# A change to a kernel

A Trainium2 kernel in Tile. Each change is traced through the code before it is run; then its result is given, and at the end why.

## The inputs

The reference program's inputs, by name, type and shape:

~~~text
L0_attn_hidden_states: float32 [8, 256, 128]
L0_attn_Wq: float32 [256, 128]
L0_attn_Wk: float32 [256, 128]
L0_attn_Wv: float32 [1024, 128]
L0_attn_Wo: float32 [128, 1024]
L0_attn_g_weight: float32 [64]
L0_ffn_gate_w: float32 [2, 128]
L0_ffn_w1: float32 [2, 128, 512]
L0_ffn_b1: float32 [2, 512]
L0_ffn_w2: float32 [2, 512, 128]
L0_ffn_b2: float32 [2, 128]
L0_ffn_sw1: float32 [128, 512]
L0_ffn_sb1: float32 [512]
L0_ffn_sw2: float32 [512, 128]
L0_ffn_sb2: float32 [128]
L1_attn_W_qkv: float32 [128, 384]
L1_attn_W_o: float32 [128, 128]
L1_ffn_Wg: float32 [8, 128]
L1_ffn_W1: float32 [8, 256, 128]
L1_ffn_W2: float32 [8, 256, 128]
L1_ffn_W3: float32 [8, 128, 256]
~~~

## The kernel

This version passes the check below. Parts that the changes do not touch are left out, as marked.

~~~python
import math
from contextlib import ExitStack
import numpy as np
import concourse.bass as bass
import concourse.tile as tile
from concourse import mybir
from concourse.masks import make_identity
from concourse._compat import with_exitstack
F32 = mybir.dt.float32
BF16 = mybir.dt.bfloat16
I32 = mybir.dt.int32
AF = mybir.ActivationFunctionType
ALU = mybir.AluOpType
AX = mybir.AxisListType
P = 128
B, T, D = 8, 256, 128
NT = B * T // P
TG = 4
NG = NT // TG
GW = TG * P
NH = 16
FD = 16
HD = 64
DH = 8
HID = 512
E, F = 8, 256
NFC = E * F // P
SN = 2 * TG + E - 1
SW = D + 2
SC = 3 * P
NEG = -1e30
LN_EPS = 1e-5
RMS_EPS = 1e-5
HEADS = [8 * f + 2 * i + j for f in range(2) for j in range(2) for i in range(4)]
# ... lines 35 to 83 left out
):
    nc = tc.nc
    early = ExitStack()
    dram = ctx.enter_context(tc.tile_pool(name="dram", bufs=1, space=bass.MemoryType.DRAM))
    cpool = ctx.enter_context(tc.tile_pool(name="const", bufs=1))
    xpool = ctx.enter_context(tc.tile_pool(name="x", bufs=6))
    gpool = ctx.enter_context(tc.tile_pool(name="group", bufs=2))
    hpool = ctx.enter_context(tc.tile_pool(name="hidden", bufs=4))
    spool = ctx.enter_context(tc.tile_pool(name="stat", bufs=4))
    first = ExitStack()
    w0pool = first.enter_context(tc.tile_pool(name="first", bufs=1, side="right"))
    layer0 = ExitStack()
    wpool = layer0.enter_context(tc.tile_pool(name="work", bufs=3))
    lpool = layer0.enter_context(tc.tile_pool(name="layer0", bufs=2))
    ps_a = early.enter_context(tc.tile_pool(name="ps_a", bufs=2, space=bass.MemoryType.PSUM))
    ps_m = early.enter_context(tc.tile_pool(name="ps_m", bufs=2, space=bass.MemoryType.PSUM))
    def m_bank(name):
        return ps_m.tile([P, 512], F32, tag="m", name=name)
    turns = [m_bank, m_bank]
    def bank(name):
        f = turns.pop(0)
        turns.append(f)
        return f(name)
    def load(src, cols, name, eng, pool=cpool):
        t = pool.tile([src.shape[0], cols], F32, tag=name, name=name, bufs=1)
        eng.dma_start(t, src)
        return t
    def load_x(g):
        t = xpool.tile([P, TG, D], F32, tag="x", name=f"x0_{g}")
        nc.sync.dma_start(
            t, x[g * GW : (g + 1) * GW, :].rearrange("(t p) d -> p t d", p=P)
        )
        return t
    def load_xt(g):
        t = lpool.tile([P, GW], F32, tag="xt", name=f"xt_{g}", bufs=NG)
        nc.sync.dma_start(t, xt[:, g * GW : (g + 1) * GW])
        return t
# ... lines 121 to 125 left out
    wo_raw = hpool.tile([P, 8 * D], F32, tag="hid", name="wo_raw")
# ... lines 127 to 137 left out
    ident = cpool.tile([P, P], F32, tag="ident", name="ident")
    make_identity(nc, ident)
    ident_bf = cpool.tile([P, P], BF16, tag="ident_bf", name="ident_bf")
    nc.vector.tensor_copy(ident_bf, ident)
    def blocks(name, inside, outside, lower):
        t = wpool.tile([P, SC], F32, tag="at", name=name)
# ... lines 144 to 155 left out
    causal = lpool.tile([P, 2 * P], F32, tag="causal", name="causal", bufs=1)
# ... lines 157 to 160 left out
    mask = cpool.tile([P, 4 * P], BF16, tag="mask", name="mask")
    for j in range(4):
        nc.vector.tensor_copy(mask[:, j * P : (j + 1) * P], neg[:, 0:P])
    before = cpool.tile([P, P], BF16, tag="before", name="before")
# ... lines 165 to 174 left out
    ones_bf = cpool.tile([P, P], BF16, tag="ones_bf", name="ones_bf")
    nc.gpsimd.memset(ones_bf, 1.0)
    slots = [
        dram.tile([SN * P, SW], F32, tag=f"slots{g}", name=f"slots{g}") for g in range(NG)
    ]
    answers = [
        dram.tile([2 * GW, D], F32, tag=f"answers{g}", name=f"answers{g}") for g in range(NG)
    ]
    empty = cpool.tile([P, SW], F32, tag="empty", name="empty")
    nc.gpsimd.memset(empty, 0.0)
    nc.gpsimd.memset(empty[:, D + 1 : D + 2], 1e6)
    for t in slots:
        nc.sync.dma_start(
            t.rearrange("(t p) w -> p t w", p=P),
            empty.unsqueeze(1).broadcast_to([P, SN, SW]),
        )
    def column(name, value):
        t = cpool.tile([P, 1], F32, tag=name, name=name)
        nc.gpsimd.memset(t, value)
        return t
# ... lines 195 to 197 left out
    wo_sb = lpool.tile([P, 8, D], F32, tag="wo", name="wo_sb", bufs=1)
# ... lines 199 to 201 left out
    ones3 = cpool.tile([3, 1], F32, tag="ones3", name="ones3")
    nc.gpsimd.memset(ones3, 1.0)
    b2col = cpool.tile([P, 1], F32, tag="b2col", name="b2col")
    gcol = cpool.tile([P, 1], F32, tag="gcol", name="gcol")
    gdiff = cpool.tile([P, P], F32, tag="gdiff", name="gdiff")
    def network_constants():
        pb = bank("pb")
        nc.tensor.matmul(pb[:, 0:1], b2_sb, ones3, start=True, stop=True)
        nc.vector.tensor_copy(b2col, pb[:, 0:1])
        nc.vector.tensor_sub(gcol, sml[:, S_GW : S_GW + 1], sml[:, S_GW + 1 : S_GW + 2])
        nc.vector.tensor_copy(gdiff, gcol.broadcast_to([P, P]))
    def transposed(src, name, eng, pbank=None, dst=None):
        pt = (pbank or bank)(f"pt_{name}")
        for t in range(TG):
            nc.tensor.transpose(pt[:, t * P : (t + 1) * P], src[:, t, :], ident)
        if dst is None:
            dst = gpool.tile([P, GW], F32, tag="xT", name=f"xT_{name}")
        if eng is nc.scalar:
            nc.scalar.copy(dst, pt)
        else:
            nc.vector.tensor_copy(dst, pt)
        return dst
    def layernorm(r, name, y=None):
        return scaled_rows(r, name, spreads(r, name), y)
    def spreads(r, name):
        n = r.shape[1]
        mv = spool.tile([P, n, 2], F32, tag="mv", name=f"mv_{name}")
        for t in range(n):
            st = spool.tile([P, 6], F32, tag="bn", name=f"bn_{name}_{t}")
            nc.vector.bn_stats(st, r[:, t, :])
            nc.vector.bn_aggr(mv[:, t, :], st)
        sd = spool.tile([P, n], F32, tag="sd", name=f"sd_{name}")
        nc.scalar.activation(sd, mv[:, :, 1], AF.Sqrt, bias=eps_ln)
        rs = spool.tile([P, n], F32, tag="rs", name=f"rs_{name}")
        nc.vector.reciprocal(rs, sd)
        return mv, rs
    def scaled_rows(r, name, spread, y=None):
        mv, rs = spread
        n = r.shape[1]
        if y is None:
            y = xpool.tile([P, n, D], F32, tag="x", name=f"x_{name}")
        for t in range(n):
            nc.vector.tensor_scalar(
                y[:, t, :],
                r[:, t, :],
                mv[:, t, 0:1],
                rs[:, t : t + 1],
                ALU.subtract,
                ALU.mult,
            )
        return y
    SQ_SCALE = 0.25 * math.sqrt(0.5)
    def attention0():
        two = cst[:, C_TWO : C_TWO + 32]
        sel = cst[:, C_SEL : C_SEL + P]
        xsum = spool.tile([P, B], F32, tag="xsum", name="xsum", bufs=1)
        vsum = spool.tile([P, 8, B], F32, tag="vsum", name="vsum", bufs=1)
        rsT = [
            lpool.tile([P, 512], F32, tag=f"rsT{i}", name=f"rsT{i}", bufs=1) for i in range(2)
# ... lines 261 to 264 left out
        def project(g):
            xT = xts[g]
            qTs[g] = lpool.tile([P, 2, GW], F32, tag="qT", name=f"qT_{g}")
            kTs[g] = gpool.tile([P, 4, GW], F32, tag="kT", name=f"kT_{g}")
            vs[g] = [
                hpool.tile([P, 2, NH * HD], F32, tag="hid", name=f"v_{g}_{s}") for s in range(2)
            ]
            def queries(f):
                pq = bank(f"pq_{g}_{f}")
                nc.tensor.matmul(
                    pq, wqk_sb[:, f * P : (f + 1) * P], xT, start=True, stop=True
                )
                nc.scalar.copy(qTs[g][:, f, :], pq)
            def keys(f):
                pk = bank(f"pk_{g}_{f}")
                nc.tensor.matmul(
                    pk, wqk_sb[:, (2 + f) * P : (3 + f) * P], xT, start=True, stop=True
                )
                for j in range(2):
                    nc.vector.tensor_scalar_mul(
                        kTs[g][:, 2 * f + j, :], pk, cst[:, C_M2 + j : C_M2 + j + 1]
                    )
            def values(t, hf):
                pv = bank(f"pv_{g}_{t}_{hf}")
                w = slice(hf * 512, (hf + 1) * 512)
                nc.tensor.matmul(
                    pv, xT[:, t * P : (t + 1) * P], wv_sb[:, w], start=True, stop=True
                )
                nc.scalar.copy(vs[g][t // 2][:, t % 2, w], pv)
# ... lines 294 to 318 left out
        def scores(n):
# ... lines 320 to 322 left out
            ps = ps_q.tile([P, 4, 512], F32, tag="q", name=f"s_{n}")
# ... lines 324 to 340 left out
            at = wpool.tile([P, 4, SC], F32, tag="at", name=f"at_{n}")
# ... lines 342 to 351 left out
        def attend0(n):
            b, s = n // 4, n % 4
            at, v = ats.pop(n), vs[b // 2][b % 2]
            py = ps_a.tile([P, 2, 2, P], F32, tag="a", name=f"py_{n}")
# ... lines 356 to 377 left out
            y = lpool.tile([P, 2, 2, P], F32, tag="y", name=f"y_{n}", bufs=11)
# ... lines 379 to 384 left out
            y2 = lpool.tile([P, 512], F32, tag="y2", name=f"y2_{n}", bufs=4)
# ... lines 386 to 388 left out
        def norms(b):
# ... lines 390 to 394 left out
            st = lpool.tile([P, 512], F32, tag="st", name=f"st_{b}", bufs=1)
            nc.vector.transpose(st, pm)
            sd = spool.tile([P, 16, 2], F32, tag="sdr", name=f"sdr_{b}")
# ... lines 398 to 406 left out
            rs = lpool.tile([P, 512], F32, tag="rs", name=f"rs_{b}", bufs=1)
            nc.vector.transpose(rs, rt)
            rs0[b] = rs
        def spread(b):
            rows = dram.tile([2, 4, 512], F32, tag="norms", name=f"nr_{b}", bufs=2)
            t = lpool.tile([P, 4, 512], F32, tag="bc", name=f"bc_{b}")
            for j in range(2):
                nc.sync.dma_start(rows[j], rs0[b][j:P:32, :])
            for j in range(2):
                nc.sync.dma_start(
                    t[j * HD : (j + 1) * HD], rows[j : j + 1].broadcast_to([HD, 4, 512])
                )
            for s in range(4):
                rs0[b, s] = t[:, s, :]
        def scaled(b, s):
            if b == B - 1:
                pb = bank(f"pbc_{b}{s}")
                r = slice(32 * s, 32 * s + 32)
                nc.tensor.matmul(pb, sel[r, :], rs0[b][r, :], start=True, stop=True)
            else:
                pb = rs0[b, s]
            yn = ys.pop(4 * b + s)
            nc.vector.tensor_mul(yn, yn, pb)
            ys[b, s] = yn.rearrange("p (c t) -> p c t", c=2)
        def outputs(b, q):
# ... lines 432 to 443 left out
            if t == 0:
                rs0["r", g] = gpool.tile([P, TG, D], F32, tag="r", name=f"r0_{g}")
# ... lines 446 to 449 left out
        def drain():
            t = [hpool.tile([P, 4, GW], F32, tag="hid", name=f"f0_{i}") for i in range(2)]
# ... lines 452 to 454 left out
            def buf(name, _):
                if name in at:
                    return at[name]
                used["hq"] += 1
                return ring[used["hq"] % 4]
            def pbank(_):
                if not ps:
                    ps.append(ps_q.tile([P, 4, 512], F32, tag="q", name="pf0"))
                used["ps"] += 1
                return ps[0][:, used["ps"] % 3, :]
# ... lines 465 to 509 left out
    def ffn0(g, buf, pbank, obank, even):
        got, hq = {}, {}
        def turn():
            got["x"] = transposed(xs[g], f"f{g}", nc.scalar)
        def split():
            pd = bank(f"pd_{g}")
            nc.tensor.matmul(pd, gdiff, got["x"], start=True, stop=True)
            got[0] = buf("x0T", g)
            nc.vector.scalar_tensor_tensor(
                got[0], pd, 0.0, got["x"], ALU.is_ge, ALU.mult
            )
            got[1] = buf("x1T", g)
            nc.gpsimd.tensor_sub(got[1], got["x"], got[0])
# ... lines 523 to 538 left out
        def down(n):
            k = (8 + n) % 12
            if n == 0:
                got["o"] = obank(f"pf_{g}")
            nc.tensor.matmul(
                got["o"],
                w2_sb[:, k * P : (k + 1) * P],
                hq.pop(n),
                start=(n == 0),
                stop=(n == 11),
            )
        def back():
            got["y"] = buf("hq", f"{g}_y")
            nc.scalar.activation(got["y"], got["o"], AF.Identity, bias=b2col)
        def ended():
            pt = pbank(f"pb_{g}")
            for t in range(TG):
                w = slice(t * P, (t + 1) * P)
                nc.tensor.transpose(pt[:, w], got["y"][:, w], ident)
            r = got["r"] = gpool.tile([P, TG, D], F32, tag="r", name=f"r1_{g}")
            nc.vector.tensor_add(r, pt.rearrange("p (t d) -> p t d", t=TG), xs[g])
            got["s"] = spreads(r, f"f{g}")
        def normed():
            xs[g] = scaled_rows(got["r"], f"f{g}", got["s"])
# ... lines 563 to 566 left out
    def in_line(lists):
        out = lists[0][:4]
        for i, pieces in enumerate(lists):
            body, ends = pieces[4:-2], pieces[-2:]
            if i + 1 < len(lists):
                after = lists[i + 1]
                body = body[:-4] + after[0:1] + body[-4:] + after[1:3]
                ends = ends[:1] + after[3:4] + ends[1:]
            out += body + ends
        return out
    def mid(name, g):
        return midpool.tile(
            [P, GW], F32, tag=name, name=f"{name}_{g}", bufs=3 if name == "hq" else 1
        )
    def o_bank(name):
        return ps_o.tile([P, 512], F32, tag="o", name=name)
    def a_bank(name):
        return ps_a.tile([P, 2, T], F32, tag="a", name=name).rearrange("p a t -> p (a t)")
    def q_bank(name):
        return ps_q.tile([P, 2, 512], F32, tag="q", name=name)[:, 0, :]
    def mid_done():
        nonlocal mpool
        mid_pools.close()
        first.close()
        mpool = ctx.enter_context(tc.tile_pool(name="layer2", bufs=2, side="right", reuse_waits="tile"))
        turns.append(o_bank)
    slot, later = [0], None
    def second_half():
        fixed, queue = {}, []
        def at(s, *piece):
            fixed.setdefault(s, []).append(piece)
# ... lines 598 to 601 left out
        maxima = [
            lpool.tile([P, 2, P], F32, tag=f"mx{i}", name=f"mx{i}", bufs=1) for i in range(2)
# ... lines 604 to 607 left out
        for i in range(2):
            t = lpool.tile([P, TG, NH, 32], F32, tag=f"vaug{i}", name=f"vaug{i}", bufs=1)
# ... lines 610 to 612 left out
        def pairs(name):
            return [
                ps_q.tile([P, 2, 512], F32, tag="q", name=f"{name}_{h}") for h in range(2)
            ]
        def inputs(g):
            rot = {}
            def turn():
                rot["x"] = transposed(xs[g], f"b{g}", nc.scalar)
                qT = lpool.tile([P, 2, GW], F32, tag="rq", name=f"rq_{g}")
                kT = gpool.tile([P, 4, GW], F32, tag="kT", name=f"kr_{g}")
                state[g] = qT, kT, vaug[g % 2]
            def rotated(n, part):
# ... lines 625 to 629 left out
                t = lpool.tile([P, 2, T], F32, tag="part", name=f"part_{g}_{n}{part}")
# ... lines 631 to 639 left out
                if part == 1:
                    full = lpool.tile([P, GW], F32, tag="rk", name=f"rk_{g}_{n}", bufs=1)
# ... lines 642 to 646 left out
                qT, kT, _ = state[g]
                if n == 0:
                    for j, rows_kept in enumerate((high, low)):
                        nc.scalar.activation(qT[:, j, :], rot[0], AF.Copy, scale=rows_kept)
                else:
                    for j in range(4):
                        nc.scalar.activation(
                            kT[:, j, :],
                            rot[1],
                            AF.Identity,
                            scale=cst[:, C_M4 + j : C_M4 + j + 1],
                            bias=cst[:, C_ONE + j : C_ONE + j + 1],
                        )
            def values():
                pv = bank(f"pw_{g}")
                for t in range(TG):
                    nc.tensor.matmul(
                        pv[:, t * P : (t + 1) * P],
                        rot["x"][:, t * P : (t + 1) * P],
                        wqkv_sb[:, 2 * P : 3 * P],
                        start=True,
                        stop=True,
                    )
                nc.scalar.copy(
                    vaug[g % 2][:, :, :, 0:DH].rearrange("p t h d -> p (t h) d"),
                    pv.rearrange("p (n d) -> p n d", d=DH),
                )
            s = 12 * g - 12
            at(s, turn)
            for n in range(2):
                at(s + 1 + 2 * n, rotated, 1 - n, 0)
                at(s + 1 + 2 * n, rotated, 1 - n, 1)
                at(s + 2 + 2 * n, masked, 1 - n)
            at(s + 6, values)
        def largest(b, part):
            qT, kT, _ = state[b // 2]
            c = (b % 2) * T
            ps = pairs(f"sa_{b}{part}")
            js = slice(0, 4) if part == 0 else slice(2 * part - 2, 2 * part)
            n_low = (3, 2, 1)[part]
            q = slice(c, c + P) if part == 0 else slice(c + P, c + T)
            k = slice(c, c + P) if part == 0 else slice(c, c + T)
            for i, r in enumerate(rows):
                o = ps[i // 2][:, i % 2, :]
                nc.tensor.matmul(
                    o.rearrange("p (j k) -> p j k", j=js.stop - js.start)[:, :n_low, :],
                    qT[r, 0, q],
                    kT[r, js.start : js.start + n_low, k],
                    start=True,
                    stop=False,
                )
            for i, r in enumerate(rows):
                if part == 1:
                    break
                o = ps[i // 2][:, i % 2, :]
                nc.tensor.matmul(
                    o.rearrange("p (j k) -> p j k", j=js.stop - js.start)[:, n_low, :],
                    qT[r, 1, q],
                    kT[r, 3, k],
                    start=False,
                    stop=False,
                )
            for i in range(4):
                o = ps[i // 2][:, i % 2, :]
                if part == 0:
                    nc.tensor.matmul(o, ident_bf, mask, start=False, stop=True)
                else:
                    nc.tensor.matmul(
                        o.rearrange("p (j k) -> p j k", j=2)[:, :, P : 2 * P],
                        ident_bf,
                        mask[:, 0 : 2 * P].rearrange("p (j k) -> p j k", j=2),
                        start=False,
                        stop=True,
                    )
            mx = maxima[b % 2][:, min(part, 1), :].rearrange("p (i r) -> p i r", r=32)
            for h in range(2):
                nc.vector.tensor_reduce(
                    mx[:, 2 * h : 2 * h + 2, 3 * js.start : 3 * js.stop - 2 : 3],
                    ps[h].rearrange("p i (j k) -> p i j k", j=js.stop - js.start),
                    AX.X,
                    ALU.max,
                    negate=True,
                )
        def turn_maxima(b):
            pt = bank(f"pmx_{b}")
            for q in range(2):
                nc.tensor.transpose(pt[:, q * P : (q + 1) * P], maxima[b % 2][:, q, :], ident)
            qT, c = state[b // 2][0], (b % 2) * T
            qms[b] = lpool.tile([P, 2, T], F32, tag="qm", name=f"qm_{b}")
            for j, rows_free in enumerate((low, high)):
                nc.vector.scalar_tensor_tensor(
                    qms[b][:, j, :],
                    pt[:, :T],
                    rows_free,
                    qT[:, j, c : c + T],
                    ALU.mult,
                    ALU.add,
                )
        def weights(b, part):
            kT = state[b // 2][1]
            c = (b % 2) * T
            ps = pairs(f"sb_{b}{part}")
            n = 2 if part < 2 else 4
            k = slice(c, c + P) if part < 2 else slice(c + P, c + T)
            q = slice(0, T) if part < 2 else slice(P, T)
            wd = T if part < 2 else P
            for jj in range(n):
                j = jj + (2 * part if part < 2 else 0)
                for i, r in enumerate(rows):
                    nc.tensor.matmul(
                        ps[i // 2][:, i % 2, jj * wd : (jj + 1) * wd],
                        kT[r, j, k],
                        qms[b][r, j // 3, q],
                        start=True,
                        stop=True,
                    )
            pr = hpool.tile([P, 4, 512], F32, tag="hid", name=f"pr_{b}{part}")
            for h in range(2):
                w = pr[:, 2 * h : 2 * h + 2, :]
                nc.scalar.activation(w, ps[h], AF.Exp)
                d = w.rearrange("p i (j q) -> p (i j) q", q=wd)[:, :, 0:P]
                last = nc.gpsimd.affine_select(
                    out=d,
                    in_=d,
                    compare_op=ALU.is_ge,
                    fill=0.0,
                    base=0,
                    pattern=[[0, 2 * n], [1, P]],
                    channel_multiplier=-1,
                )
            prs[b, part] = pr
            return last
        def attend1(b, j):
            va = state[b // 2][2]
            t, jp, jj = 2 * (b % 2), j // 2, j % 2
            if jj == 0:
                pas[b] = ps_a.tile([P, 2, T], F32, tag="a", name=f"pa_{b}{jp}")
            pa = pas[b]
            for m in range(2):
                for i, r in enumerate(rows):
                    nc.tensor.matmul(
                        pa[r, jj, :] if m == 0 else pa[r, jj, P:T],
                        va[:, t + m, 4 * i + j, :],
                        prs[b, jp][:, i, jj * T : (jj + 1) * T]
                        if m == 0
                        else prs[b, 2][:, i, j * P : (j + 1) * P],
                        start=(m == 0),
                        stop=(m == 1),
                    )
            if j == 0:
                ysb[b] = lpool.tile([P, 4, T], F32, tag="ya", name=f"ya_{b}", bufs=1)
            if jj == 1:
                nc.scalar.copy(ysb[b][:, 2 * jp : 2 * jp + 2, :], pa)
        def turned(b, q):
            pt = bank(f"pyt_{b}{q}")
            for j in range(4):
                nc.tensor.transpose(
                    pt[:, j * P : (j + 1) * P], ysb[b][:, j, q * P : (q + 1) * P], ident
                )
            heads = pt.rearrange("p (n r) -> p n r", r=32)
            den = spool.tile([P, NH, 1], F32, tag="den", name=f"den_{b}{q}")
            nc.vector.reciprocal(den, heads[:, :, DH : DH + 1])
            if q == 0:
                aug[b] = lpool.tile([P, 2, D], F32, tag="y1", name=f"y1_{b}")
            nc.vector.tensor_mul(
                aug[b][:, q, :].rearrange("p (n d) -> p n d", d=DH),
                heads[:, :, 0:DH],
                den.broadcast_to([P, NH, DH]),
            )
        def back1(b):
            y = aug.pop(b)
            pt = bank(f"pyu_{b}")
            for q in range(2):
                nc.tensor.transpose(pt[:, q * P : (q + 1) * P], y[:, q, :], ident)
            yTs[b] = lpool.tile([P, T], F32, tag="y1T", name=f"y1T_{b}")
            nc.scalar.copy(yTs[b], pt[:, :T])
        def ended1(b):
            g, s = b // 2, b % 2
            yT = yTs.pop(b)
            po = bank(f"pz_{b}")
            for q in range(2):
                nc.tensor.matmul(
                    po[:, q * P : (q + 1) * P],
                    yT[:, q * P : (q + 1) * P],
                    wo1_sb,
                    start=True,
                    stop=True,
                )
            if s == 0:
                rs[g] = gpool.tile([P, TG, D], F32, tag="r", name=f"r2_{g}")
            nc.vector.tensor_add(
                rs[g][:, 2 * s : 2 * s + 2, :],
                po[:, : 2 * P].rearrange("p (q d) -> p q d", q=2),
                xs[g][:, 2 * s : 2 * s + 2, :],
            )
            if s == 1:
                at(6 * (b + 2) + 4, normed1, g, spreads(rs[g], f"b{g}"))
        def normed1(g, spread):
            pay = [
                route.tile([P, TG, SW], F32, tag=f"pay{r}", name=f"pay{g}{r}") for r in range(2)
            ]
            xs[g] = scaled_rows(rs[g], f"b{g}", spread, pay[0][:, :, 0:D])
            nc.scalar.copy(pay[1][:, :, 0:D], xs[g])
            routed(g, pay, 12 * g + 22)
        nets, slot_is = {}, {}
        def routed(g, pay, s):
            turn, scores, chances, count, places = gates(g, xs[g], pay)
            def placed():
                slot_is[g], nets[g] = places()
            late = g == NG - 1
            for i, piece in zip((1, 2, 3, 4, 5) if late else (2, 3, 4, 5, 7), (turn, scores, count, placed, chances)):
                at(s + i, piece)
            for t in range(TG):
                at(s + (6 + t // 2 if late else 8 + t), sent, g, pay, t)
            at(s + (9 if late else 12), begun, g)
        def sent(g, pay, t):
            for r in range(2):
                i = nc.gpsimd.indirect_dma_start(
                    out=slots[g],
                    out_offset=bass.IndirectOffsetOnAxis(
                        ap=slot_is[g][:, t, r : r + 1], axis=0
                    ),
                    in_=pay[r][:, t, :],
                    in_offset=None,
                )
                apart(i, f"slots{g}")
        def begun(g):
            pieces = networks(g, nets[g])
            i = max(len(queue) - 8, 0)
            queue[i:i] = pieces[:2]
            queue.extend(pieces[2:] if i else [(None,)] * 4 + pieces[2:])
        for g in range(NG):
            inputs(g)
        for b in range(B):
            at(6 * (b + 1) + 5, turned, b, 0)
            at(6 * (b + 1) + 5, turned, b, 1)
            at(6 * (b + 2) + 2, back1, b)
            at(6 * (b + 2) + 3, ended1, b)
        queue += in_line(
            [ffn0(g, mid, bank, o_bank, lambda _: slot[0] % 2 == 0) for g in range(1, NG)]
        )
        s = -14
        while s < 6 * B or fixed or queue:
            slot[0] = s
            b, k = s // 6, s % 6
            if s == FREE:
                mid_done()
            if s == LATE:
                turns.extend([a_bank, q_bank, q_bank])
            if 0 <= b < B:
                if k == 0:
                    turn_maxima(b)
            if k % 2 == 0 and 0 <= b + 1 < B:
                largest(b + 1, k // 2)
            if k % 2 == 1 and 0 <= b < B:
                weights(b, k // 2)
            for f, *a in fixed.pop(s, ()):
                f(*a)
            n, left = 0, len(queue)
            if s < FREE and left:
                ends = [i for i, f in enumerate(queue) if f[0].__name__ == "normed"]
                n = -(-(ends[0] + 1) // (12 * (NG - len(ends)) - 13 - s))
            elif s < LATE:
                n = 2 - s % 2
            elif s < LAST:
                n = -(-left // (LAST - s))
            else:
                n = 6
            for _ in range(min(n, len(queue))):
                f, *a = queue.pop(0)
                if f is not None:
                    f(*a)
            if 1 <= k <= 4 and 0 <= b - 1 < B:
                attend1(b - 1, k - 1)
            s += 1
    def gates(g, x3, pay):
        got = {}
        def turn():
            dst = route.tile([P, GW], F32, tag="gT", name=f"gT_{g}", bufs=1)
            got["xT"] = transposed(x3, f"g{g}", nc.scalar, dst=dst)
        def scores():
            pg = bank(f"pe_{g}")
            for t in range(TG):
                nc.tensor.matmul(
                    pg[:, E * t : E * (t + 1)],
                    got["xT"][:, t * P : (t + 1) * P],
                    sml[:, S_WG : S_WG + E],
                    start=True,
                    stop=True,
                )
            got["ranks"] = ranks(g, pg)
        def count():
            got["counts"] = counts(g, got["ranks"][2])
        return (
            turn,
            scores,
            lambda: chances(g, *got["ranks"], pay),
            count,
            lambda: places(g, got["counts"], got["ranks"][3]),
        )
    def ranks(g, pg):
        s = spool.tile([P, TG, E], F32, tag="gs", name=f"gs_{g}")
        nc.vector.tensor_copy(s.rearrange("p t e -> p (t e)"), pg[:, : E * TG])
        shape = [P, TG, E, E]
        other = s.unsqueeze(2).broadcast_to(shape)
        own = s.unsqueeze(3).broadcast_to(shape)
        gt = spool.tile(shape, F32, tag="gt", name=f"gt_{g}", bufs=1)
        nc.vector.tensor_tensor(gt, other, own, ALU.is_gt)
        ge = spool.tile(shape, F32, tag="ge", name=f"ge_{g}", bufs=1)
        nc.vector.tensor_tensor(ge, other, own, ALU.is_ge)
        ge_f = ge.rearrange("p t a b -> p t (a b)")
        nc.vector.tensor_mul(
            ge_f,
            ge_f,
            cst[:, C_TRI : C_TRI + E * E].unsqueeze(1).broadcast_to([P, TG, E * E]),
        )
        nc.vector.tensor_max(gt, gt, ge)
        rank = spool.tile([P, TG, E], F32, tag="rank", name=f"rank_{g}")
        nc.vector.tensor_reduce(rank, gt, AX.X, ALU.add)
        chosen = route.tile([P, TG + 1, E], BF16, tag="chosen", name=f"chosen_{g}")
        nc.gpsimd.memset(chosen[:, TG, :], 0.0)
        nc.vector.tensor_single_scalar(chosen[:, 0:TG, :], rank, 2.0, op=ALU.is_lt)
        ranked = route.tile([P, TG, 2, E], F32, tag="ranked", name=f"ranked_{g}")
        for n in range(2):
            nc.vector.tensor_single_scalar(ranked[:, :, n, :], rank, float(n), op=ALU.is_equal)
        return s, rank, chosen, ranked
    def chances(g, s, rank, chosen, ranked, pay):
        top = spool.tile([P, TG, 1], F32, tag="top", name=f"top_{g}")
        nc.vector.tensor_reduce(top, s, AX.X, ALU.max)
        nc.vector.tensor_sub(s, s, top.broadcast_to([P, TG, E]))
        ex = spool.tile([P, TG, E], F32, tag="ex", name=f"ex_{g}")
        nc.scalar.activation(ex, s, AF.Exp)
        num = spool.tile([P, TG, E], F32, tag="num", name=f"num_{g}")
        nc.vector.scalar_tensor_tensor(num, rank, 2.0, ex, ALU.is_lt, ALU.mult)
        den = spool.tile([P, TG, 1], F32, tag="gden", name=f"gden_{g}")
        nc.vector.tensor_reduce(den, num, AX.X, ALU.add)
        rec = spool.tile([P, TG, 1], F32, tag="grec", name=f"grec_{g}")
        nc.vector.reciprocal(rec, den)
        gt = spool.tile([P, TG, E], F32, tag="gate", name=f"gate_{g}")
        nc.vector.tensor_mul(gt, num, rec.broadcast_to([P, TG, E]))
        w = spool.tile([P, TG, 2, E], F32, tag="gw", name=f"gw_{g}")
        nc.vector.tensor_mul(w, ranked, gt.unsqueeze(2).broadcast_to([P, TG, 2, E]))
        for n in range(2):
            nc.vector.tensor_reduce(pay[n][:, :, D : D + 1], w[:, :, n, :], AX.X, ALU.add)
            nc.vector.tensor_copy(
                pay[n][:, :, D + 1], cst[:, C_DEST + n : C_DEST + 2 * TG : 2]
            )
    def counts(g, chosen):
        n = TG
        pc = bank(f"pc1_{g}")
        pcv = pc[:, : E * (n + 1)].rearrange("p (t e) -> p t e", e=E)
        nc.tensor.matmul(
            pc[:, : E * (n + 1)],
            before,
            chosen.rearrange("p t e -> p (t e)"),
            start=True,
            stop=False,
        )
        for t in range(n):
            nc.tensor.matmul(
                pcv[:, t + 1 :, :],
                ones_bf,
                chosen[:, t : t + 1, :].broadcast_to([P, n - t, E]),
                start=False,
                stop=(t == n - 1),
            )
        return pcv
    def places(g, pcv, ranked):
        n = TG
        cnt = spool.tile([P, n + 1, E], F32, tag="cnt", name=f"cnt_{g}", bufs=1)
        nc.vector.tensor_copy(cnt, pcv)
        q = spool.tile([P, E, n], F32, tag="cq", name=f"cq_{g}", bufs=1)
        nc.vector.tensor_tensor(
            q,
            cnt[:, n, :].unsqueeze(2).broadcast_to([P, E, n]),
            cst[:, C_FULL : C_FULL + n].unsqueeze(1).broadcast_to([P, E, n]),
            ALU.is_gt,
        )
        tiles = spool.tile([P, E], F32, tag="tiles", name=f"tiles_{g}", bufs=1)
        nc.vector.tensor_reduce(tiles, q, AX.X, ALU.add)
        w = spool.tile([P, E, E], F32, tag="cw", name=f"cw_{g}", bufs=1)
        nc.vector.tensor_tensor(
            w,
            tiles.unsqueeze(1).broadcast_to([P, E, E]),
            cst[:, C_TRI : C_TRI + E * E].rearrange("p (a b) -> p a b", a=E),
            ALU.mult,
        )
        base = spool.tile([P, E], F32, tag="base", name=f"base_{g}", bufs=1)
        nc.vector.tensor_reduce(base, w, AX.X, ALU.add)
        place = spool.tile([P, n, E], F32, tag="place", name=f"place_{g}", bufs=1)
        nc.vector.scalar_tensor_tensor(
            place,
            base.unsqueeze(1).broadcast_to([P, n, E]),
            float(P),
            cnt[:, 0:n, :],
            ALU.mult,
            ALU.add,
        )
        pick2 = spool.tile([P, n, 2, E], F32, tag="pick2", name=f"pick2_{g}", bufs=1)
        nc.vector.tensor_tensor(
            pick2, ranked, place.unsqueeze(2).broadcast_to([P, n, 2, E]), ALU.mult
        )
        slot = spool.tile([P, n, 2], F32, tag="slot", name=f"slot_{g}", bufs=1)
        nc.vector.tensor_reduce(slot, pick2, AX.X, ALU.add)
        slot_i = spool.tile([P, n, 2], I32, tag="slot_i", name=f"slot_i_{g}", bufs=2)
        nc.vector.tensor_copy(slot_i, slot)
        nc.vector.tensor_add(base, base, tiles)
        u = spool.tile([P, SN, E], F32, tag="cu", name=f"cu_{g}", bufs=1)
        nc.vector.tensor_tensor(
            u,
            base.unsqueeze(1).broadcast_to([P, SN, E]),
            cst[:, C_TILE : C_TILE + SN].unsqueeze(2).broadcast_to([P, SN, E]),
            ALU.is_le,
        )
        nets = spool.tile([P, SN], F32, tag="nets", name=f"nets_{g}", bufs=1)
        nc.vector.tensor_reduce(nets, u, AX.X, ALU.add)
        nets_i = spool.tile([P, SN], I32, tag="nets_i", name=f"nets_i_{g}", bufs=3)
        nc.vector.tensor_scalar_min(nets_i, nets, float(E - 1))
        return slot_i, nets_i
    def apart(i, group):
        tc.declare_no_dep(i.ins, group=group, reason="each row is written once")
        tc.add_to_no_dep_group(group, i.ins)
    def networks(g, nets_i):
        xg, xT, h, hT, di, gs, net = {}, {}, {}, {}, {}, {}, {}
        n_chunks = -(-SN // TG)
        n_pairs = -(-SN // 2)
        def fetch(c):
            k = min(TG, SN - c * TG)
            xg[c] = mpool.tile([P, TG, SW], F32, tag="xg", name=f"xg_{g}{c}", bufs=3)
            nc.sync.dma_start(
                xg[c][:, :k, :],
                slots[g][c * GW : c * GW + k * P, :].rearrange("(t p) w -> p t w", p=P),
            )
        def turn_in(c):
            k = min(TG, SN - c * TG)
            pt = bank(f"px_{g}{c}")
            for t in range(k):
                nc.tensor.transpose(pt[:, t * P : (t + 1) * P], xg[c][:, t, 0:D], ident)
            xT[c] = mpool.tile([P, GW], F32, tag="xTs", name=f"xTs_{g}{c}")
            if slot[0] % 2 == 0 and slot[0] < LATE:
                nc.scalar.copy(xT[c][:, : k * P], pt[:, : k * P])
            else:
                nc.vector.tensor_copy(xT[c][:, : k * P], pt[:, : k * P])
            gs[c] = spool.tile([P, TG], F32, tag="gs4", name=f"gs4_{g}{c}")
            nc.gpsimd.tensor_copy(gs[c][:, :k], xg[c][:, :k, D])
            di[c] = spool.tile([P, TG], I32, tag="di", name=f"di_{g}{c}")
            nc.gpsimd.tensor_copy(di[c][:, :k], xg[c][:, :k, D + 1])
            if c + 2 < n_chunks:
                fetch(c + 2)
        def up(i):
            net[i] = nc.values_load(
                nets_i[0:1, i : i + 1],
                engines=[mybir.EngineType.PE],
                min_val=0,
                max_val=E - 1,
                skip_runtime_bounds_check_because="a count of at most 8, and no more than 7",
            )
            ph = bank(f"pg_{g}{i}")
            nc.tensor.matmul(
                ph,
                xT[i // TG][:, (i % TG) * P : (i % TG + 1) * P],
                e12_sb[:, bass.ds(net[i], 1), :].rearrange("p e f -> p (e f)"),
                start=True,
                stop=True,
            )
            h[i] = mpool.tile([P, F], F32, tag="hg", name=f"hg_{g}{i}", bufs=4)
            sl = mpool.tile([P, F], F32, tag="sl", name=f"sg_{g}{i}")
            if slot[0] < LATE:
                nc.scalar.activation(sl, ph[:, 0:F], AF.Tanh, scale=0.5)
                nc.vector.scalar_tensor_tensor(sl, sl, 1.0, ph[:, 0:F], ALU.add, ALU.mult)
                nc.vector.scalar_tensor_tensor(
                    h[i], sl, 0.5, ph[:, F : 2 * F], ALU.mult, ALU.mult
                )
            else:
                nc.scalar.activation(sl, ph[:, 0:F], AF.Silu)
                nc.vector.tensor_mul(h[i], ph[:, F : 2 * F], sl)
        def turn(m):
            k = min(2, SN - 2 * m)
            pt = bank(f"pt_{g}{m}")
            for a in range(k):
                for c in range(2):
                    w = slice((2 * a + c) * P, (2 * a + c + 1) * P)
                    nc.tensor.transpose(pt[:, w], h[2 * m + a][:, c * P : (c + 1) * P], ident)
            hT[m] = mpool.tile([P, 4, P], F32, tag="hT", name=f"hT_{g}{m}")
            nc.scalar.copy(
                hT[m][:, : 2 * k].rearrange("p a q -> p (a q)"), pt[:, : 2 * k * P]
            )
        def down(m):
            k = min(2, SN - 2 * m)
            po = bank(f"pd1_{g}{m}")
            yg = mpool.tile([P, 2, D], F32, tag="yg", name=f"yg_{g}{m}", bufs=3)
            for a in range(k):
                i = 2 * m + a
                for c in range(2):
                    nc.tensor.matmul(
                        po[:, a * P : (a + 1) * P],
                        hT[m][:, 2 * a + c, :],
                        e3_sb[:, bass.ds(net[i], 1), c * D : (c + 1) * D].rearrange(
                            "p e d -> p (e d)"
                        ),
                        start=(c == 0),
                        stop=(c == 1),
                    )
            for a in range(k):
                i = 2 * m + a
                c, t = i // TG, i % TG
                gt = gs[c][:, t : t + 1]
                if a == 0 and slot[0] >= LATE:
                    nc.vector.tensor_scalar_mul(yg[:, a, :], po[:, a * P : (a + 1) * P], gt)
                else:
                    nc.scalar.activation(
                        yg[:, a, :], po[:, a * P : (a + 1) * P], AF.Copy, scale=gt
                    )
                j = nc.gpsimd.indirect_dma_start(
                    out=answers[g],
                    out_offset=bass.IndirectOffsetOnAxis(ap=di[c][:, t : t + 1], axis=0),
                    in_=yg[:, a, :],
                    in_offset=None,
                    bounds_check=2 * GW - 1,
                    oob_is_err=False,
                )
                apart(j, f"answers{g}")
            if m == n_pairs - 1:
                joined(g)
        out = [(fetch, 0), (fetch, 1), (turn_in, 0)]
        for m in range(n_pairs + 2):
            for i in (2 * m, 2 * m + 1):
                if i < SN:
                    out.append((up, i))
                if i == 2 * m and m % 2 == 0 and m // 2 + 1 < n_chunks:
                    out.append((turn_in, m // 2 + 1))
            if 0 <= m - 1 < n_pairs:
                out.append((turn, m - 1))
            if m - 2 >= 0:
                out.append((down, m - 2))
        return out
    def joined(g):
        got = {}
        def fetched():
            y = got["y"] = mpool.tile([P, TG, 2, D], F32, tag="yb", name=f"yb_{g}")
            a = answers[g].rearrange("(t p r) d -> p t r d", t=TG, r=2)
            if g < NG - 1:
                nc.sync.dma_start(y, a)
            else:
                for t in range(TG):
                    nc.sync.dma_start(y[:, t], a[:, t])
        def added(ts):
            r, y = got["y"][:, ts, 0, :], got["y"][:, ts, 1, :]
            nc.vector.tensor_add(r, r, y)
            nc.vector.tensor_add(r, r, xs[g][:, ts, :])
        def spread(ts):
            got["s", ts.start] = spreads(got["y"][:, ts, 0, :], f"o{g}{ts.start}")
        def stored(ts):
            y = scaled_rows(
                got["y"][:, ts, 0, :], f"o{g}", got["s", ts.start], got["y"][:, ts, 1, :]
            )
            nc.sync.dma_start(
                out[g * GW + ts.start * P : g * GW + ts.stop * P, :].rearrange(
                    "(t p) d -> p t d", p=P
                ),
                y,
            )
        s = slot[0] + 3 - slot[0] % 2
        later(s, fetched)
        if g < NG - 1:
            for i, f in enumerate((added, spread, stored)):
                later(s + (2 + 2 * i if s < LATE else 1 + i), f, slice(0, TG))
        else:
            for h in range(2):
                for f in (added, spread, stored):
                    later(s + 1, f, slice(2 * h, 2 * h + 2))
    with (
        layer0,
        tc.tile_pool(name="ps_q", bufs=1, space=bass.MemoryType.PSUM) as ps_q,
        tc.manual_schedule(engines={mybir.EngineType.PE}),
    ):
        attention0()
    early.close()
    mid_pools = ExitStack()
    route = ctx.enter_context(tc.tile_pool(name="route", bufs=3, reuse_waits="tile"))
    e12_sb = load(e12, 2 * E * F, "e12", nc.sync, route).rearrange("p (e f) -> p e f", e=E)
    e3_sb = load(e3, E * F, "e3", nc.sync, route).rearrange("p (e d) -> p e d", e=E)
    lpool = ctx.enter_context(tc.tile_pool(name="layer1", bufs=2, reuse_waits="tile"))
    midpool = mid_pools.enter_context(tc.tile_pool(name="mid", bufs=1, side="right", reuse_waits="tile"))
    ps_q = ctx.enter_context(tc.tile_pool(name="ps_q", bufs=2, space=bass.MemoryType.PSUM, reuse_waits="tile"))
    ps_a = ctx.enter_context(tc.tile_pool(name="ps_a", bufs=1, space=bass.MemoryType.PSUM, reuse_waits="tile"))
    ps_m = ctx.enter_context(tc.tile_pool(name="ps_m", bufs=2, space=bass.MemoryType.PSUM, reuse_waits="tile"))
    ps_o = ctx.enter_context(tc.tile_pool(name="ps_o", bufs=1, space=bass.MemoryType.PSUM, reuse_waits="tile"))
    mpool = None
    FREE, LATE, LAST = 24, 6 * (B + 1), 6 * (B + 1) + 14
    with tc.manual_schedule(engines={mybir.EngineType.PE}):
        second_half()
_ORDER = [
    "x",
    "xt",
    "wqk",
    "wv",
    "wo",
    "small",
    "b2",
    "w1",
    "w2",
    "wqkv",
    "wsw",
    "wo1",
    "e12",
    "e3",
    "consts",
]
def laid_out(i):
    def chunks(w, n):
        return w.reshape(n, P, -1).transpose(1, 0, 2).reshape(P, -1)
    order = np.array(
        [128 * n + 32 * a + 8 * ((j - 1) % 4) + d for n in range(2) for a in range(4) for j in range(4) for d in range(DH)]
    )
    w1 = np.concatenate([i["L0_ffn_w1"], i["L0_ffn_sw1"][None]])
    w2 = np.concatenate([i["L0_ffn_w2"], i["L0_ffn_sw2"][None]])
    b1 = np.concatenate([i["L0_ffn_b1"], i["L0_ffn_sb1"][None]])
    qkv = i["L1_attn_W_qkv"]
    return {
        "x": i["L0_attn_hidden_states"].reshape(B * T, D),
        "wqk": np.concatenate([i["L0_attn_Wq"].T, i["L0_attn_Wk"].T], 1),
        "xt": i["L0_attn_hidden_states"].reshape(B * T, D).T,
        "wv": i["L0_attn_Wv"].reshape(NH, HD, D)[HEADS].reshape(NH * HD, D).T,
        "wo": chunks(i["L0_attn_Wo"].T.reshape(NH, HD, D)[HEADS].reshape(NH * HD, D), 8),
        "small": np.concatenate(
            [
                i["L0_ffn_gate_w"].T,
                i["L1_ffn_Wg"].T,
                b1.reshape(12, P).T,
                np.tile(i["L0_attn_g_weight"], 2)[:, None],
            ],
            1,
        ),
        "b2": np.concatenate([i["L0_ffn_b2"], i["L0_ffn_sb2"][None]]),
        "w1": w1.transpose(1, 0, 2).reshape(P, -1),
        "w2": chunks(w2.reshape(12 * P, D), 12),
        "wqkv": np.concatenate([qkv[:, order], qkv[:, 2 * D :]], 1),
        "wsw": qkv[:, order].reshape(D, 2 * NH, 2, DH // 2)[:, :, ::-1].reshape(D, 2 * D),
        "wo1": i["L1_attn_W_o"].reshape(4, 4, DH, D).transpose(1, 0, 2, 3).reshape(D, D),
        "e12": np.concatenate([i["L1_ffn_W1"], i["L1_ffn_W2"]], 1).reshape(2 * E * F, D).T,
        "e3": chunks(i["L1_ffn_W3"].transpose(0, 2, 1).reshape(E * F, D), NFC),
        "consts": shape_constants(),
    }
def kernel(**inputs):
    import concourse.bacc as bacc
    from concourse.bass_utils import run_bass_kernel_spmd
    given = laid_out({k: np.asarray(v) for k, v in inputs.items()})
    nc = bacc.Bacc("TRN2", target_bir_lowering=False, num_devices=1)
    arrays, args = {}, []
    for name in _ORDER:
        a = np.ascontiguousarray(given[name])
        arrays[f"in_{name}"] = a
        args.append(
            nc.dram_tensor(
                f"in_{name}", a.shape, mybir.dt.from_np(a.dtype), kind="ExternalInput"
            ).ap()
        )
    args.append(nc.dram_tensor("out_0", (B * T, D), F32, kind="ExternalOutput").ap())
    with tile.TileContext(nc) as tc:
        network(tc, *args)
    r = run_bass_kernel_spmd(nc, [arrays], core_ids=[0])
    return r.results[0]["out_0"].reshape(B, T, D)
~~~

## The check

Each version is built for the chip and then run in the instruction-level simulator with its race detector on. The run must end, and the outputs must be finite and agree with the reference within bounds. A version can fail by a data race, a semaphore race, a deadlock, NaN or inf, wrong values, a read of memory that it has not written, or a refusal by the build. The simulator fills memory that was never written with NaN and refuses most reads of bytes that still belong to an earlier tile. Tile gives a tile its slot at its first write; tiles of one tag take their slots in the order in which the code first writes them, while other ready work may be reordered; a deadlock over slots is found when the kernel is built. The race detector takes semaphore waits and drains, with what follows from them, as order. Queue order serves between TensorE's matmuls and transposes, except in the row-tile case below; on another engine it does not order a compute instruction's write after an earlier compute instruction's read, whatever the distance. It also counts as data races, when nothing orders them, two engines on one PSUM bank and 32-partition quadrant, reads included; two matmuls from different row tiles of one tiling mode into one bank and quadrant; and two Pool instructions in which different Q7 cores both read or both write the same 16 partitions, the cores being counted from each operand's start partition. A wait on an engine's compute instruction covers its earlier compute instructions. Most reads of SBUF or PSUM bytes last written under another tensor's name are refused, padding included.

## Change 1, to the kernel above

~~~diff
--- before.py
+++ after.py
@@ -1234,7 +1234,9 @@
     ps_o = ctx.enter_context(tc.tile_pool(name="ps_o", bufs=1, space=bass.MemoryType.PSUM, reuse_waits="tile"))
     mpool = None
     FREE, LATE, LAST = 24, 6 * (B + 1), 6 * (B + 1) + 14
-    with tc.manual_schedule(engines={mybir.EngineType.PE}):
+    with tc.manual_schedule(
+        engines={mybir.EngineType.PE, mybir.EngineType.Activation, mybir.EngineType.DVE, mybir.EngineType.Pool, mybir.EngineType.SP}
+    ):
         second_half()
 _ORDER = [
     "x",
~~~

### Trace

1. The diff has one hunk, at the `with` around `second_half()`. The engine set of `tc.manual_schedule` grows from PE alone to PE, Activation, DVE, Pool and SP. No tile, tag, shape, index or operand changes. What changes is the queue order of every instruction traced in `second_half`: on all five engines it becomes the order in which the code writes them, where before only PE was held to that.

2. Values and space: the dataflow and the tile sizes are as before, and Tile still derives the semaphores from the accesses. No new operand appears. What remains is slot waits: an instruction that releases a slot can no longer move ahead of an earlier-written one on its own engine.

3. Question: does any tile stay live past the first write of a later tile that needs its slot? Network tags first. `hg` has bufs=4: `up(2m)` and `up(2m+1)` come before `turn(m-1)`, so four are live, which fits. `hT` has 2: `turn(m-1)` comes before `down(m-2)`, so two are live. `xTs` has 2: `turn_in(2)` follows `up(4)`, and `xT[0]` was last read by `up(3)`. `xg` has 3: `fetch(c + 2)` is written after the reads in `turn_in(c)`. `nets_i` has 3: `placed` for g=3 falls at step 62, and group 0's last piece pops near step 57. All of these close.

4. PSUM banks next. Most pieces read their bank before they return. `counts` does not: it returns `pcv`, and its only reader is `nc.vector.tensor_copy(cnt, pcv)` in `places`, a later piece. With `s = 12 * g + 22` and offsets (2, 3, 4, 5, 7), `count` sits at s+4 and `placed` at s+5. For g=1 that is steps 38 and 39.

5. Bank rotation: at FREE=24 `mid_done` runs `turns.append(o_bank)`, which gives [m, m, o] until LATE=54. Tag "m" has two slots and "o" has one. Every third `bank` call therefore asks for the same kind.

6. Queue by hand from step 34, where `begun(0)` finds the queue empty: `fetch 0`, `fetch 1`, four None, `turn_in 0`, `up 0`. Pops are 2 on even steps and 1 on odd: 34 takes both fetches, 35 to 37 take the four Nones, and 38 takes `turn_in(0)` and `up(0)`.

7. Calls after `pc1_1`, in written order: at step 38 `px_00` and `pg_00`; then step 39's fixed list. `ended1` for b=4 is at 6*6+3=39 and was registered before the loop; `placed` for g=1 was registered at step 34. So `pz_4` is the third call and precedes `placed`. `weights` and `attend1` use tags "q" and "a".

8. Question: could `pz_4` use another free slot? If `pc1_1` is in "m", the other "m" slot may be free, which would save it. The phase has to be counted from step 24. Calls there: `turn_maxima(4)`, `inputs(3)` turn, gate turn (3). Step 25: two `rotated`, gate scores (6). Step 26: `back1(2)`, `count(0)` (8). Step 27: two `rotated`, `ended1(2)` (11). Step 29: 13. Step 30: `turn_maxima(5)`, `values` (15). Step 32: 16. Step 33: 17. Step 35: 19. Step 36: 21. Step 37: 22. Step 38: `back1(4)` 23, `count(1)` 24. Call 24 is an "o" turn, and so is call 27, `pz_4`. The lines of `rotated` that take a bank are left out; this count takes one bank per call, as its `[P, 2, T]` result suggests.

9. Following it: `ps_o` has bufs=1. The PE matmul into `pz_4` needs the slot of `pc1_1`, whose release needs the DVE copy to `cnt`. On DVE, `nc.vector.tensor_add(rs[g]..., po...)` of `ended1(4)` is written before that copy and reads `pz_4`. PE waits for DVE's later instruction, and DVE waits for PE. Before the change the copy could pass the add, since its input came from step 38. Held in order, it cannot.

10. Repeat for g=2: `count` at 50, `placed` at 51. Thirty bank calls separate the two counts, so the phase is the same, and two pops plus `ended1(6)` come between. The same cycle stands there. At g=0 `pc1_0` is call 8, an "m" turn, with a second slot to rotate through, so it may survive.

11. Weighing: extra in-order queueing gives no new race or value change. The slot cycle at step 39 comes first and is certain under the counted phase, or under any strict rotation of slots. The residual doubt is the hidden bank use in `rotated`. The forecast is a deadlock over slots, found at build.

Verdict before the run: it deadlocks (chance of passing: 7 in 100).

### Result

The version deadlocked.

~~~text
DeadlockException: Deadlock detected!
Tile pz_4_3510 (needed by I-3511, InstMatmult from kernel.py::828) is waiting for a slot of tag 'o' of pool 'ps_o' (bufs=1); all of that tag's slots are held by pc1_1_3457.
If the tiles on a line above must be live at the same time, raise bufs= for their tag or give some of them another tag.
  line 1308, in kernel: with tile.TileContext(nc) as tc:
~~~

## Trying a fix

Step 9 found it: `pc1_1` holds the one slot of tag `o` in `ps_o`, and `pz_4` at line 828 needs it. The copy to `cnt` belongs in `counts`. The same slip keeps `pay00` through `xs[0]` past `pay30`'s first write.

~~~diff
--- before.py
+++ after.py
@@ -846,6 +846,7 @@
                 route.tile([P, TG, SW], F32, tag=f"pay{r}", name=f"pay{g}{r}") for r in range(2)
             ]
-            xs[g] = scaled_rows(rs[g], f"b{g}", spread, pay[0][:, :, 0:D])
-            nc.scalar.copy(pay[1][:, :, 0:D], xs[g])
+            xs[g] = scaled_rows(rs[g], f"b{g}", spread)
+            for p in pay:
+                nc.scalar.copy(p[:, :, 0:D], xs[g])
             routed(g, pay, 12 * g + 22)
         nets, slot_is = {}, {}
@@ -1011,9 +1012,9 @@
                 stop=(t == n - 1),
             )
-        return pcv
-    def places(g, pcv, ranked):
-        n = TG
         cnt = spool.tile([P, n + 1, E], F32, tag="cnt", name=f"cnt_{g}", bufs=1)
         nc.vector.tensor_copy(cnt, pcv)
+        return cnt
+    def places(g, cnt, ranked):
+        n = TG
         q = spool.tile([P, E, n], F32, tag="cq", name=f"cq_{g}", bufs=1)
         nc.vector.tensor_tensor(
~~~

`counts` now empties its bank before `pz_4`, and `cnt` lives one step in its single slot. By the queue count, `added(0)` falls at step 60, after `normed1(3)` at 58 needs a fourth `pay0` slot of three. Keeping `xs[g]` under tag `x` frees `pay00` after `sent`; about four of its six slots are live, and no space is added. The remaining risk is a similar wait in left-out lines, such as `rotated` or `ffn0`. Chance of passing: 77 in 100.

The patched version passed the check.

The run confirms that the patched version builds and passes; it was not run on a chip. The patch cures the fault and keeps all five engines in code order. It gives up one thing: ScalarE makes one more copy per group, into `pay[0]`. The `x` hunk was not tested alone, so the second cycle rests on the count, which takes the left-out `later` to register like `at`. Instead, `pay0` could get a fourth slot, if space allows.

## Why change 1 failed

The rule is the check's: tiles of one tag are first written in code order, and a deadlock over slots is found at build. On an engine held to code order, the use that frees a slot therefore has to be written before any instruction there that depends on the slot's next tile. Before the change DVE was not held, so the `cnt` copy could be placed ahead of the add in `ended1`.

On a chip. The build stops while the instructions are being ordered, so no program exists and nothing reaches a chip.

The trace in hindsight. The forecast was right. Steps 4 and 7 to 9 decided it and hold: the late reader of `pcv`, the bank phase, and the DVE order. Step 3 checked only the network tags and missed `pay0`, whose view `xs[0]` is read in `added` after `normed1` for g=3 needs the slot, both on DVE. That is likely a second cycle; the build stopped before it, and the patched version removes it without a run that shows it. Step 8 took one bank per `rotated` call, whose lines are left out; the message agrees with the phase that this gives. Step 10's doubt over g=0 is settled so far that the reported stop is in group 1; its cycle for g=2 was not reached. The patched version has neither, because `counts` now copies `pcv` at once for every group.

To carry over. When a change holds a further engine to code order, look for each tile, in PSUM or SBUF, whose last use is written in a later piece, views kept under another name included. Count the slots to see whether a tile first written in between finds all of its tag's slots held, and whether that engine has to wait for it before it reaches that use.
